# A change to a kernel

A Trainium2 kernel in raw Bass. Each change is traced through the code before it is run; then its result is given, and at the end why.

## The inputs

From the reference program:

~~~python
kernel_name = 'mk_conv_preact_d4_conv_nchw256_r4_e70b4d'
~~~

The reference program's inputs, by name, type and shape:

~~~text
x: float32 [16, 64, 56, 56]
L0_conv_W: float32 [64, 64]
L0_conv_b: float32 [64]
L1_conv_offset_w: float32 [27, 64, 3, 3]
L1_conv_offset_b: float32 [27]
L1_conv_dcn_w: float32 [64, 64, 3, 3]
L2_conv_w_i2s: float32 [64, 64]
L2_conv_b_i2s: float32 [64]
L2_conv_w_ih: float32 [256, 64]
L2_conv_b_ih: float32 [256]
L2_conv_b_hh: float32 [256]
L2_conv_k0: float32 [64, 64]
L2_conv_k1: float32 [64, 64]
L2_conv_b_s2s: float32 [64]
L3_conv_w_conv: float32 [64, 64, 3, 3]
L3_conv_w_p: float32 [18, 64, 3, 3]
L3_conv_b_p: float32 [18]
L3_conv_w_m: float32 [9, 64, 3, 3]
L3_conv_b_m: float32 [9]
L3_conv_w_ad: float32 [3, 64, 3, 3]
L3_conv_b_ad: float32 [3]
~~~

## The kernel

This version passes the check below. Parts that the changes do not touch are left out, as marked.

~~~python
import numpy as np
from contextlib import ExitStack
import concourse.bass as bass
from concourse import mybir
F32 = mybir.dt.float32
I32 = mybir.dt.int32
U32 = mybir.dt.uint32
ALU = mybir.AluOpType
ACT = mybir.ActivationFunctionType
P = 128
C = 64
H = W = 56
PIX = H * W
NCH = 7
CH = PIX // NCH
ROWS = CH // W
QT = -(-PIX // P)
QLAST = PIX - (QT - 1) * P
TAPS = 9
TPC = 2 * CH // P
PW = W + 2
TJ = 26
TROWS = TJ * P
PREPS = NCH + 1
GPW = (ROWS * PREPS + 2) * PW
STEPS = H + W - 1
SLOTS = STEPS + 1
GN_EPS = 1e-5
NORM_EPS = 1e-12
S_BUFS = 2
A_BUFS = 5
G_BUFS = 4
def column_ap(base, offset, dims):
    return bass.AP(base.tensor, base.offset + offset, [list(base.ap[0])] + [list(d) for d in dims])
def wait_apart(eng, sem, value):
    eng.wait_ge(sem, value)
    eng.nop(nofuse=True)
class Count:
    def __init__(self, i, per):
        self.i, self.per, self.n = i, per, 0
    def __call__(self):
        self.n += 1
        return self.i * self.per + self.n
class Norm:
    OWN = NCH + 3
    def __init__(self, sem, sb, name):
        self.moments_ready = sem(name + "_moments_ready")
        self.group_ready = sem(name + "_group_ready")
        self.var_ready = sem(name + "_var_ready")
        self.std_ready = sem(name + "_std_ready")
        self.stats = sb(name + "_stats", [P, NCH, 6])
        self.mv = sb(name + "_mv", [P, 2])
        self.moments = sb(name + "_moments", [P, 2])
        self.group = sb(name + "_group", [P, 2])
        self.negvar = sb(name + "_negvar", [P, 1])
        self.std = sb(name + "_std", [P, 1])
        self.rstd = sb(name + "_rstd", [P, 1])
    def vector(self, v, i, x, psum, own, own_sem):
# ... lines 59 to 65 left out
        v.scalar_tensor_tensor(out=self.moments[:, 1:2], in0=self.mv[:, 0:1], scalar=self.mv[:, 0:1],
                               in1=self.mv[:, 1:2], op0=ALU.mult, op1=ALU.add).then_inc(self.moments_ready, 1)
        v.wait_ge(self.group_ready, i + 1)
        v.tensor_copy(self.group[:, :], psum).then_inc(own_sem, 1)
# ... lines 70 to 75 left out
    def tensor(self, pe, i, psum, pair_mean):
        pe.wait_ge(self.moments_ready, 2 * i + 2)
        pe.matmul(psum, pair_mean, self.moments[:, :], start=True, stop=True).then_inc(self.group_ready, 1)
    def scalar(self, act, i, eps):
        act.wait_ge(self.var_ready, i + 1)
        act.activation(self.std[:, :], self.negvar[:, :], ACT.Sqrt, bias=eps, scale=-1.0).then_inc(self.std_ready, 1)
def store_skewed(eng, xs, i, d, sk, stored):
    for a in (0, 1):
        dst = xs[:, d * C:(d + 1) * C, bass.ds(2 * i + a, 1), :].rearrange("t c a r -> c t (a r)")
        eng.dma_start(dst, sk[a * C:(a + 1) * C, :].rearrange("p (t r) -> p t r", r=H)).then_inc(stored, 16)
def diagonals(sk):
    return column_ap(sk, 0, [[H + 1, H], [H, W]])
def sampled_layer(nc, sem, PS, K, tag, x, xin, hs, out, tables, groups, taps, adaptive, pairs, att=None, xs=None):
    NB = 1 if att else 2
    with ExitStack() as ctx:
        def sb(name, shape, dt=F32):
            return ctx.enter_context(nc.sbuf_tensor(tag + name, shape, dt))
        def sm(name):
            return sem(tag + name)
        CT = TPC * TAPS
        X = [sb(f"x{n}", [P, PIX]) for n in range(NB)]
        GP = [sb(f"gp{n}", [P, GPW]) for n in range(NB)]
        IU = [sb(f"iu{n}", [P, PREPS * CT], U32) for n in range(NB)]
        W4 = (sb("corner_w", [P, 4 * CT])[:, :] if att else PS[:, 6, 0:4 * CT]).rearrange("p (r q) -> p r q", q=4)
        ST = sb("sampleT", [P, 5, 2 * CH])
        GB = sb("gathered", [P, G_BUFS, TAPS, 4 * C])
        TS = sb("table_rows", [P, 2, 2, 2 * P])
        OW = sb("ow", [P, TAPS, C])
        OB = sb("ob", [C, 1])
        WK = sb("wk", [P, 5, C])
        S = sb("sample", [P, 2, TAPS * C])
        DRAIN = sb("drain", [P, 1])
        OM = sb("om", [C, C + CH + C])
        OMT = sb("omT", [P, TPC, 32])
        POS, FF, GT, LO, HI = (sb(n, [P, 2, TPC, TAPS]) for n in ("pos", "floor", "gt", "lo", "hi"))
        FI = sb("floor_i", [P, 2, TPC, TAPS], I32)
        MS, WL, WH = (sb(n, [P, TPC, TAPS]) for n in ("mask", "w_lo", "w_hi"))
        IX = sb("ix", [P, CT])
# ... lines 114 to 126 left out
        if att:
            XR = sb("x_res", [P, CH])
            XA = sb("x_att", [P, PIX])
            KEY = sb("key", [P, 2, PIX])
            VALS = sb("values", [P, PIX + QT * P])
            VAL = VALS[:, 0:PIX]
            VT = VALS[:, PIX:].rearrange("p (k c) -> p k c", c=P)
            assert SLOTS * H == 2 * PIX
            SK = [KEY[:, :, :].rearrange("p a f -> p (a f)"), VALS[:, 0:2 * PIX]]
            G = VT[:, :, :].rearrange("p k c -> p (k c)")[:, 0:PIX]
            AW = sb("weights", [P, A_BUFS, 2, CH])
            SQ, LEN, RLEN = (AW[:, 0], AW[:, 1]), AW[:, 2], AW[:, 3]
            SKG = AW[:, :, :, :].rearrange("p b a f -> p (b a f)")[:, 0:PIX]
# ... lines 140 to 143 left out
            WV = sb("wv", [P, P])
            BV = sb("bv", [P, 1])
            gna = Norm(lambda n: sm("att_" + n), sb, "att_gn")
            own_att = sm("own_att"); ga_ready = sm("ga_ready")
            val_mm = sm("val_mm"); sq_ready = sm("sq_ready"); len_mm = sm("len_mm")
            len_ready = sm("len_ready"); kv_ready = sm("kv_ready")
            vt_mm = sm("vt_mm"); vt_ready = sm("vt_ready")
            scores_ready = sm("scores_ready"); relu_done = sm("relu_done"); sum_done = sm("sum_done")
            squared = sm("squared")
            xin_ready = sm("xin_ready"); xin_stored = sm("xin_stored")
        else:
            HD = sb("h", [P, 2, STEPS * H])
            STAGE = sb("image_rows", [P, 2, 2 * P + PW])
            rows_staged = sm("rows_staged"); h_loaded = sm("h_loaded"); h_used = sm("h_used"); own_add = sm("own_add")
        ROW_BANK = 2 if att else 0
        EARLY = range(6)
        BESIDE = [range(6, 8), range(8, 10), range(10, 12), range(12, TJ // 2), (), (), ()]
        VG = -(-QT // 4)
        RG = TJ // 2
        OWN = 35 if adaptive else 10
        ZEROED = 3 + NB + (1 if att else 0)
        OWN_ATT = Norm.OWN + 2 * NCH
        W_DMAS = 4 * len(groups) + 2 + (4 if att else 0)
        BACK = [G_BUFS if t >= G_BUFS else (TPC if t + G_BUFS >= TPC else TPC - G_BUFS) for t in range(TPC)]
        USES = [len([t for t in range(TPC) if t % G_BUFS == b]) for b in range(G_BUFS)]
        assert 3 * TPC + 2 < QT
        def rounds(eng, prepare, body):
            if att:
                body(0, None, 0, None, None)
                with eng.Fori(1, pairs) as i:
                    body(i, i - 1, 0, (i - 1) * PREPS + 1, (i - 1, 0, (i - 1) * PREPS))
                body(None, pairs - 1, 0, (pairs - 1) * PREPS + 1, (pairs - 1, 0, (pairs - 1) * PREPS))
            else:
                prepare(0, 0, 0)
                with eng.Fori(0, pairs // 2 - 1) as u:
                    for b in (0, 1):
                        m = 2 * u + b
                        body(None, m, b, m * NCH + 1, (m + 1, 1 - b))
                m = pairs - 2
                body(None, m, 0, m * NCH + 1, (m + 1, 1))
                body(None, m + 1, 1, (m + 1) * NCH + 1, None)
        def keys(k):
            return P if k < QT - 1 else QLAST
        def by_chunk(eng, chunk):
            with eng.Fori(0, NCH if att else NCH - 1) as j:
                chunk(j, False)
            if not att:
                chunk(NCH - 1, True)
        block = ctx.enter_context(nc.Block())
        @block.sync
        def _(sp):
            sp.wait_ge(zeroed, ZEROED)
            for a in (0, 1):
# ... lines 197 to 202 left out
                if att:
                    sp.dma_start(WV[a * C:(a + 1) * C, a * C:(a + 1) * C], att[0]).then_inc(w_loaded, 16)
                    sp.dma_start(BV[a * C:(a + 1) * C, :], att[1]).then_inc(w_loaded, 16)
            sp.dma_start(WK[0:C, :, :], taps[0::2].rearrange("k c o -> c k o")).then_inc(w_loaded, 16)
            sp.dma_start(WK[C:P, 0:4, :], taps[1::2].rearrange("k c o -> c k o")).then_inc(w_loaded, 16)
            def load(src, i, to):
                sp.dma_start(to[:, :], src[bass.ds(i, 1)].rearrange("a p f -> (a p) f")).then_inc(x_loaded, 16)
            def load_h(i):
                for d in (0, 1):
                    for a in (0, 1):
                        src = hs[1:SLOTS, d, bass.ds((2 * i + a) * H, H), :].rearrange("t r c -> t (r c)")\
                            .rearrange("t (c r) -> c t r", c=C)
                        sp.dma_start(HD[a * C:(a + 1) * C, d, :].rearrange("p (t r) -> p t r", r=H), src)\
                            .then_inc(h_loaded, 16)
            def write_group(m, b, h, odd):
                g = 2 * h + odd
                wait_apart(sp, rows_ready, m * RG + g + 1)
                for a in (0, 1):
                    rows = tables[b][bass.ds(a * TROWS + g * 2 * P, 2 * P), :]
                    sp.dma_start(rows.rearrange("(j p) f -> p j f", p=P), TS[:, odd, :, a * P:(a + 1) * P])\
                        .then_inc(rows_stored[odd], 16)
            def table_complete(m):
                wait_apart(sp, rows_stored[0], (m + 1) * ((RG + 1) // 2) * 32)
                wait_apart(sp, rows_stored[1], (m + 1) * (RG // 2) * 32)
                sp.sem_inc(table_written, 1)
            def write_table(m, b):
                for g in range(RG):
                    write_group(m, b, g // 2, g % 2)
                table_complete(m)
            def prepare(m, b, q):
                load(x, m, X[b])
                load_h(m)
                write_table(m, b)
                wait_apart(sp, h_used, m + 1)
                load_h(m + 1)
            def body(i, m, b, q, nxt):
                if att:
# ... lines 240 to 245 left out
                    write_table(m, 0)
                    sp.dma_start(xin[bass.ds(m, 1)].rearrange("a p f -> (a p) f"), X[0][:, :]).then_inc(xin_stored, 16)
                    wait_apart(sp, xin_stored, 16 * m + 16)
                    if i is None:
                        wait_apart(sp, y_stored, 16 * NCH * m + 1)
                elif nxt:
# ... lines 252 to 254 left out
                    if not isinstance(n, int):
                        wait_apart(sp, h_used, n + 1)
                        load_h(n + 1)
                def chunk(j, last):
                    c = m * NCH + j
                    dst = out[bass.ds(m, 1), :, bass.ds(j * CH, CH)].rearrange("a p f -> (a p) f")
                    if att:
                        wait_apart(sp, y_stored, 16 * c + 1)
                        sp.dma_start(XR[:, :], xin[bass.ds(m, 1), :, bass.ds(j * CH, CH)].rearrange("a p f -> (a p) f"))\
                            .then_inc(xr_loaded, 16)
                        if i is None:
                            wait_apart(sp, skg_ready, j + 1)
                            sp.dma_start(X[0][:, :], out[bass.ds(j, 1)].rearrange("a p f -> (a p) f")).then_inc(sk_loaded, 16)
                    elif nxt:
                        write_group(n, nb, j, 0)
                        if last:
                            table_complete(n)
                        else:
                            write_group(n, nb, j, 1)
                    wait_apart(sp, y_ready, c + 2)
                    if not att:
                        wait_apart(sp, y_stored, 16 * c + 1)
                    sp.dma_start(dst, XR[:, :] if att else X[b][:, bass.ds(j * CH, CH)]).then_inc(y_stored, 16)
                    if att and i is None:
                        wait_apart(sp, left_ready, j + 1)
                        store_skewed(sp, xs, j, 0, SK[0], left_stored)
                        wait_apart(sp, right_ready, j + 2)
                        store_skewed(sp, xs, j, 1, SK[1], right_stored)
# ... lines 283 to 289 left out
        def _(pool):
# ... lines 291 to 312 left out
            def body(i, m, b, q, nxt):
# ... lines 314 to 316 left out
                for j in range(NCH):
                    c = m * NCH + j
                    wait_apart(pool, coords_ready, q + j + 1)
                    for t in range(TPC):
# ... lines 321 to 324 left out
                        for k in range(TAPS):
                            n = (j * TPC + t) * TAPS + k
                            ix = IU[b][:, n:n + 1]
                            pool.indirect_dma_start(GB[:, g, k, :], None, tables[b],
                                                    bass.IndirectOffsetOnAxis(ap=ix, axis=0)).then_inc(gathered[g], 16)
            rounds(pool, lambda m, b, q: None, body)
        @block.tensor
        def _(pe):
            pe.wait_ge(w_loaded, 16 * W_DMAS)
            pe.wait_ge(zeroed, ZEROED)
            def offsets(q, jj, b):
                for k in range(TAPS):
                    win = column_ap(GP[b][:, :], (k // 3) * PW + k % 3 + jj * (ROWS * PW), [[PW, ROWS], [1, W]])
                    mm = pe.matmul(PS[0:C, 7, 0:CH], OW[:, k, :], win, start=(k == 0), stop=(k == TAPS - 1))
                mm.then_inc(om_mm, 1)
            def turn_offsets(q):
                wait_apart(pe, om_ready, q + 1)
                for s in range(8):
                    px = s * P if s < 4 else (s - 1) * P - CH
                    mm = pe.transpose(PS[:, 5, s * C:(s + 1) * C], OM[:, C + px:C + px + P], K.ident[0:C, 0:C])
                mm.then_inc(omT_mm, 1)
            def prepare_norm(m):
                gn.tensor(pe, m, PS[:, 7, 0:2], K.pair_mean[:, :])
                wait_apart(pe, g_ready, m + 2)
            def turn_rows(src, odd):
                for jj in (0, 1):
                    for h in (0, 1):
                        o = PS[:, ROW_BANK + odd, jj * 2 * P:(jj + 1) * 2 * P].rearrange("p (a h c) -> p a h c", a=2, h=2)[:, :, h, :]
                        mm = pe.transpose(o, src[:, jj * P + h * PW:(jj + 1) * P + h * PW], K.ident[:, :])
                mm.then_inc(rows_mm, 1)
            def prepare(m, b, q):
                prepare_norm(m)
                for g in range(RG):
                    turn_group(m, b, g)
                offsets(q, 0, b)
                turn_offsets(q)
                wait_apart(pe, omT_ready, q + 1)
            def prepare_both(m, b, q, i):
                prepare_norm(m)
                for g in EARLY:
                    turn_group(m, b, g)
                offsets(q, 0, b)
                turn_offsets(q)
                wait_apart(pe, omT_ready, q + 1)
                prepare_attention(i, lambda j: [turn_group(m, b, g) for g in BESIDE[j]])
            def turn_group(m, b, g):
                if g >= 2:
                    wait_apart(pe, rows_ready, m * RG + g - 1)
                turn_rows(GP[b][:, 2 * g * P:], g % 2)
                if g == RG - 1:
                    wait_apart(pe, rows_ready, (m + 1) * RG)
            def prepare_attention(i, beside=None):
                gna.tensor(pe, i, PS[:, 7, 0:2], K.pair_mean[:, :])
                pe.wait_ge(ga_ready, i + 1)
                for j in range(-1, NCH):
                    if j + 1 < NCH:
                        if j >= 1:
                            pe.wait_ge(sq_ready, i * NCH + j)
                        pe.matmul(PS[:, 5 - (j + 1) % 2, 0:CH], WV[:, :], G[:, (j + 1) * CH:(j + 2) * CH],
                                  start=True, stop=True).then_inc(val_mm, 1)
                    if j < 0:
                        continue
# ... lines 387 to 389 left out
                    for a in (0, 1):
                        mm = pe.matmul(PS[:, a, 0:CH], K.image_ones[:, :], SQ[j % 2][:, a, :], start=True, stop=True)
                    mm.then_inc(len_mm, 1)
                    if beside:
                        beside(j)
                wait_apart(pe, kv_ready, (i + 1) * NCH)
                for g in range(VG):
                    if g >= 2:
                        wait_apart(pe, vt_ready, i * VG + g - 1)
                    for k in range(4 * g, min(4 * g + 4, QT)):
                        mm = pe.transpose(PS[0:keys(k), 2 + g % 2, (k % 4) * P:(k % 4 + 1) * P],
                                          VAL[:, k * P:k * P + keys(k)], K.ident[:, :])
                    mm.then_inc(vt_mm, 1)
                wait_apart(pe, vt_ready, (i + 1) * VG)
            def scores(c, j, k):
                wait_apart(pe, relu_done, c * QT + 1 + max(k - 1, 0))
                for a in (0, 1):
                    r = slice(a * C, (a + 1) * C)
                    mm = pe.matmul(PS[0:keys(k), 2 * (k % S_BUFS) + a, 0:CH], KEY[r, 0, k * P:k * P + keys(k)],
                                   KEY[r, 0, j * CH:(j + 1) * CH], start=True, stop=True)
                mm.then_inc(scores_ready, 1)
            def add_values(c, k):
                if k == 0:
                    pe.wait_ge(xin_ready, c + 1)
                wait_apart(pe, squared, c * QT + k + 1)
                n = keys(k)
                for a in (0, 1):
                    mm = pe.matmul(PS[a * C:(a + 1) * C, 4, 0:CH], VT[0:n, k, a * C:(a + 1) * C],
                                   AW[0:n, k % A_BUFS, a, :], start=(k == 0), stop=(k == QT - 1),
                                   skip_group_check=True)
                mm.then_inc(sum_done, 1)
            def turn_samples(c, t, q):
                if t == 0:
                    pe.wait_ge(omT_ready, q + 1)
                pe.wait_ge(samples_ready, c * TPC + t + 1 + TPC)
                pe.wait_ge(samplesT_ready, c * TPC + t + 1)
                for s in range(5):
                    n = P if s < 4 else C
                    mm = pe.transpose(PS[0:n, 5 + 2 * (s // 4), (s % 4) * P:(s % 4 + 1) * P],
                                      S[:, t % 2, s * P:s * P + n], K.ident[:, :])
                mm.then_inc(samplesT_mm, 1)
            def apply_taps(c):
                pe.wait_ge(samplesT_ready, (c + 1) * TPC + 1)
                pe.wait_ge(y_ready, c + 1)
                for a in (0, 1):
                    for s in range(5):
                        n = P if s < 4 else C
                        mm = pe.matmul(PS[a * C:(a + 1) * C, 7, 0:CH], WK[0:n, s, :], ST[0:n, s, a * CH:(a + 1) * CH],
                                       start=(s == 0), stop=(s == 4), skip_group_check=True)
                mm.then_inc(conv_done, 1)
            def sampling_chunk(m, b, q, nxt, j, last):
                if nxt or not last:
                    pe.wait_ge(y_ready, m * NCH + j + 1)
                    offsets(q + j, 0 if last else j + 1, nxt[1] if last else b)
                    turn_offsets(q + j)
                for t in range(TPC):
                    turn_samples(m * NCH + j, t, q + j if nxt or not last else q + j - 1)
                    if att and t == TPC - 2:
                        gns.tensor(pe, j, PS[:, 0, 0:2], K.pair_mean[:, :])
                    odd = (t - 2) // 2
                    if nxt and (t == 2 or t == 4 and not last):
                        wait_apart(pe, rows_ready, nxt[0] * RG + 2 * j + odd)
                        if last:
                            turn_rows(GP[nxt[1]][:, 2 * (RG - 1) * P:], odd)
                        else:
                            wait_apart(pe, rows_staged, (nxt[0] - 1) * (RG - 1) + 2 * j + odd + 1)
                            turn_rows(STAGE[:, odd], odd)
                apply_taps(m * NCH + j)
            def body(i, m, b, q, nxt):
# ... lines 459 to 472 left out
                else:
                    for j in range(NCH):
                        scores(i * NCH + j, j, 0)
                        for k in range(QT):
# ... lines 477 to 480 left out
                            if m is not None and k == 0:
                                pe.wait_ge(y_ready, m * NCH + j + 1)
                                offsets(q + j, j + 1, b)
                            if m is not None and k == 2:
# ... lines 485 to 492 left out
        def _(act):
            act.wait_ge(w_loaded, 16 * W_DMAS)
            act.wait_ge(zeroed, ZEROED)
            def take_offsets(q):
                act.wait_ge(om_mm, q + 1)
                act.wait_ge(omT_mm, q + 1)
                act.activation(OM[:, C:C + CH], PS[0:C, 7, 0:CH], ACT.Identity, bias=OB[:, :]).then_inc(om_ready, 1)
            def take_turned(q):
                act.wait_ge(omT_mm, q + 2)
                act.wait_ge(coords_ready, q + 1)
                o = PS[:, 5, :].rearrange("p (s a f) -> p s a f", s=8, a=2)
                act.activation(OMT[:, 0:3, :], o[:, 0:3, 0, :], ACT.Copy)
                act.activation(OMT[0:C, 3, :], o[0:C, 3, 0, :], ACT.Copy)
                act.activation(OMT[C:P, 3, :], o[C:P, 4, 1, :], ACT.Copy)
                act.activation(OMT[:, 4:7, :], o[:, 5:8, 1, :], ACT.Copy).then_inc(omT_ready, 1)
                act.wait_ge(omT_ready, q + 1)
                act.activation(MS[:, :, :], OMT[:, :, 18:27], ACT.Sigmoid).then_inc(sig_ready, 1)
                if adaptive:
                    act.activation(AD[:, :, :], OMT[:, :, 27:30], ACT.Sigmoid).then_inc(sig_ready, 1)
            def take_rows(m, h, odd):
                g = 2 * h + odd
                act.wait_ge(rows_mm, m * RG + g + 1)
                if not (isinstance(g, int) and g < 2):
                    act.wait_ge(rows_stored[odd], (m * ((RG + 1 - odd) // 2) + h) * 32)
                act.activation(TS[:, odd, :, :], PS[:, ROW_BANK + odd, :].rearrange("p (j f) -> p j f", j=2), ACT.Copy)\
                    .then_inc(rows_ready, 1)
            def prepare(m, b, q):
                gn.scalar(act, m, K.gn_eps[:, :])
                for g in range(RG):
                    take_rows(m, g // 2, g % 2)
                take_offsets(q)
                take_turned(q)
            def prepare_both(m, b, q, i):
                gn.scalar(act, m, K.gn_eps[:, :])
                for g in EARLY:
                    take_rows(m, g // 2, g % 2)
                take_offsets(q)
                take_turned(q)
                prepare_attention(i, lambda j: [take_rows(m, g // 2, g % 2) for g in BESIDE[j]])
# ... lines 532 to 560 left out
            def relu(c, k):
                n = keys(k)
                act.wait_ge(scores_ready, c * QT + k + 1)
                act.wait_ge(sum_done, c * QT + k + 1)
                act.activation(AW[0:n, k % A_BUFS], PS[0:n, 2 * (k % S_BUFS):2 * (k % S_BUFS) + 2, 0:CH],
                               ACT.Relu).then_inc(relu_done, 1)
                act.wait_ge(relu_done, c * QT + k + 2)
                act.activation(AW[0:n, k % A_BUFS], AW[0:n, k % A_BUFS], ACT.Square).then_inc(squared, 1)
            def evict_samples(c, t):
                if t == 0:
                    act.wait_ge(conv_done, c + 1)
                act.wait_ge(samplesT_mm, c * TPC + t + 3)
                act.activation(ST[:, 0:4, t * P:(t + 1) * P], PS[:, 5, :].rearrange("p (s f) -> p s f", s=4), ACT.Copy)
                act.activation(ST[0:C, 4, t * P:(t + 1) * P], PS[0:C, 7, 0:P], ACT.Copy).then_inc(samplesT_ready, 1)
            def sampling_chunk(m, b, q, nxt, j, last):
                if nxt or not last:
                    take_offsets(q + j)
                    take_turned(q + j)
                if nxt and not last:
                    for odd in (0, 1):
                        act.activation(STAGE[:, odd, :], GP[nxt[1]][:, bass.ds((4 * j + 2 * odd) * P, 2 * P + PW)], ACT.Copy)\
                            .then_inc(rows_staged, 1)
                for t in range(TPC):
                    evict_samples(m * NCH + j, t)
                    if att and t == TPC - 2:
                        gns.scalar(act, j, K.gn_eps[:, :])
                        act.wait_ge(sk_zeroed, 2)
                        act.wait_ge(skg_ready, j + 2)
                        act.wait_ge(right_stored, 32 * j + 1)
                        act.activation(diagonals(SK[1]), SKG.rearrange("p (h w) -> p h w", h=H)[:, :, ::-1], ACT.Copy)\
                            .then_inc(right_ready, 1)
                    if nxt and (t == 2 or t == 4 and not last):
                        take_rows(nxt[0], j, (t - 2) // 2)
# ... lines 594 to 620 left out
        def _(v):
# ... lines 622 to 624 left out
            def normalize_for_sampling(m, b):
# ... lines 626 to 629 left out
                else:
                    v.wait_ge(x_loaded, 16 * m + 16)
                    v.wait_ge(h_loaded, 64 * m + 64)
                    xv = xb[:, :].rearrange("p (h w) -> p h w", h=H)
                    v.tensor_tensor(xv, xv, column_ap(HD[:, 0, :], 0, [[H + 1, H], [H, W]]), ALU.add).then_inc(own_add, 1)
                    v.wait_ge(own_add, m + 1)
                    low = xv[:, 1:H, ::-1]
                    v.tensor_tensor(low, low, column_ap(HD[:, 1, :], 0, [[H + 1, H - 1], [H, W]]), ALU.add)\
                        .then_inc(h_used, 1)
                    v.wait_ge(h_used, m + 1)
                gn.vector(v, m, xb, PS[:, 7, 0:2], own, own_gn)
                inner = column_ap(GP[b][:, :], PW + 1, [[PW, H], [1, W]])
                v.tensor_scalar(inner, xb[:, :].rearrange("p (h w) -> p h w", h=H), gn.group[:, 0:1], gn.rstd[:, :],
                                ALU.subtract, ALU.mult).then_inc(g_ready, 1)
            def own_step(own, ins):
                ins.then_inc(own_dve, 1)
                v.wait_ge(own_dve, own())
            def place(q, jj, own):
                tiles = slice(0, TPC) if isinstance(jj, int) else bass.ds(jj * TPC, TPC)
                did = lambda ins: own_step(own, ins)
                v.wait_ge(omT_ready, q + 1)
                for s in (0, 1):
                    ins = v.tensor_tensor(POS[:, s], K.base[:, s, tiles, :], OMT[:, :, s * TAPS:(s + 1) * TAPS], ALU.add)
                did(ins)
                v.wait_ge(sig_ready, (q + 1) * (2 if adaptive else 1))
                if adaptive:
                    did(v.tensor_scalar(AD2[:, :, :], AD[:, :, :], -1.0, 1.0, ALU.mult, ALU.add))
                    did(v.tensor_scalar(AD[:, :, :], AD2[:, :, :], -0.5, 4.0, ALU.add, ALU.mult))
                    did(v.tensor_scalar(AD2[:, :, :], AD2[:, :, :], 2.0, None, ALU.mult))
                    py, px = POS[:, 0], POS[:, 1]
                    did(v.tensor_tensor(py[:, :, 0:3], py[:, :, 0:3], AD2[:, :, :], ALU.subtract))
                    did(v.tensor_tensor(py[:, :, 6:9], py[:, :, 6:9], AD2[:, :, :], ALU.add))
                    for r in range(3):
                        left, right = px[:, :, 3 * r:3 * r + 1], px[:, :, 3 * r + 2:3 * r + 3]
                        did(v.tensor_tensor(left, left, AD2[:, :, 0:1], ALU.subtract))
                        did(v.tensor_tensor(right, right, AD2[:, :, 2:3], ALU.add))
                        mk = MS[:, :, 3 * r:3 * r + 3]
                        did(v.tensor_tensor(mk, mk, AD[:, :, :], ALU.mult))
                    did(v.tensor_scalar(POS[:, :], POS[:, :], -1.0, float(PW), ALU.max, ALU.min))
                    did(v.tensor_copy(FI[:, :], POS[:, :]))
                    did(v.tensor_copy(FF[:, :], FI[:, :]))
                    did(v.tensor_tensor(GT[:, :], FF[:, :], POS[:, :], ALU.is_gt))
                    did(v.tensor_tensor(FF[:, :], FF[:, :], GT[:, :], ALU.subtract))
                    did(v.tensor_tensor(FF[:, :], FF[:, :], POS[:, :], ALU.subtract))
                    did(v.tensor_scalar(GT[:, :], POS[:, :], 1.0, None, ALU.is_lt))
                    did(v.tensor_scalar(LO[:, :], POS[:, :], float(PW - 2), None, ALU.is_gt))
                    did(v.tensor_tensor(GT[:, :], GT[:, :], LO[:, :], ALU.add))
                    did(v.tensor_tensor(FF[:, :], FF[:, :], GT[:, :], ALU.mult))
                    did(v.tensor_tensor(POS[:, :], POS[:, :], FF[:, :], ALU.add))
                did(v.tensor_scalar(POS[:, :], POS[:, :], 0.0, float(PW - 1), ALU.max, ALU.min))
            def split(own):
                did = lambda ins: own_step(own, ins)
                did(v.tensor_copy(FI[:, :], POS[:, :]))
                did(v.tensor_copy(FF[:, :], FI[:, :]))
                did(v.tensor_tensor(GT[:, :], FF[:, :], POS[:, :], ALU.is_gt))
                did(v.tensor_tensor(FF[:, :], FF[:, :], GT[:, :], ALU.subtract))
                did(v.tensor_scalar(FF[:, :], FF[:, :], float(PW - 2), None, ALU.min))
                did(v.tensor_tensor(HI[:, :], POS[:, :], FF[:, :], ALU.subtract))
                did(v.tensor_scalar(LO[:, :], HI[:, :], -1.0, 1.0, ALU.mult, ALU.add))
            def index_rows(jj, b, own):
                rows = slice(0, CT) if isinstance(jj, int) else bass.ds(jj * CT, CT)
                flat = "p t k -> p (t k)"
                own_step(own, v.scalar_tensor_tensor(out=IX[:, :], in0=FF[:, 0].rearrange(flat), scalar=float(PW),
                                                     in1=FF[:, 1].rearrange(flat), op0=ALU.mult, op1=ALU.add))
                v.tensor_tensor(IU[b][:, rows], IX[:, :], K.image_row[:, :], ALU.add)
                v.tensor_tensor(WL[:, :, :], LO[:, 1], MS[:, :, :], ALU.mult)
                v.tensor_tensor(WH[:, :, :], HI[:, 1], MS[:, :, :], ALU.mult).then_inc(coords_ready, 1)
                assert own.n == OWN, (own.n, OWN)
            def positions(q, jj, b):
                own = Count(q, OWN)
                place(q, jj, own)
                split(own)
                index_rows(jj, b, own)
            def corner_weights(c, q):
                v.wait_ge(coords_ready, q + 2)
                flat = "p t k -> p (t k)"
                for n, (yw, xw) in enumerate(((LO, WL), (HI, WL), (LO, WH), (HI, WH))):
                    ins = v.tensor_tensor(W4[:, :, n], yw[:, 0].rearrange(flat), xw[:, :, :].rearrange(flat), ALU.mult)
                ins.then_inc(corners_ready, 1)
                v.wait_ge(corners_ready, c + 1)
            def normalize_for_attention(i):
                own = Count(i, OWN_ATT)
                v.wait_ge(x_loaded, 16 * i + 16)
                gna.vector(v, i, XA, PS[:, 7, 0:2], own, own_att)
                v.tensor_scalar(G[:, :], XA[:, :], gna.group[:, 0:1], gna.rstd[:, :], ALU.subtract, ALU.mult)\
                    .then_inc(ga_ready, 1)
                return own
            def keys_and_values(i, own):
                for j in range(NCH):
                    px = slice(j * CH, (j + 1) * CH)
                    v.wait_ge(len_ready, i * NCH + j + 1)
                    v.tensor_scalar(RLEN[:, :, :], LEN[:, :, :], NORM_EPS, None, ALU.max).then_inc(own_att, 1)
                    v.wait_ge(own_att, own())
                    v.reciprocal(RLEN[:, :, :], RLEN[:, :, :]).then_inc(own_att, 1)
                    v.wait_ge(own_att, own())
                    for a in (0, 1):
                        r = slice(a * C, (a + 1) * C)
                        v.tensor_tensor(KEY[r, 0, px], G[r, px], RLEN[r, 0, :], ALU.mult)
                    v.tensor_tensor(VAL[:, px], VAL[:, px], RLEN[:, 1, :], ALU.mult).then_inc(kv_ready, 1)
            def weigh_corners(c, t):
                g = t % G_BUFS
                v.wait_ge(gathered[g], (c * USES[g] + t // G_BUFS + 1) * 16 * TAPS)
                g4 = GB[:, g].rearrange("p k (q c) -> p (k q) c", q=4)
                w4 = W4[:, t * TAPS:(t + 1) * TAPS, :].rearrange("p k q -> p (k q)")\
                    .unsqueeze(2).to_broadcast([P, 4 * TAPS, C])
                v.tensor_tensor(g4, g4, w4, ALU.mult).then_inc(weighed, 1)
            def add_columns(c, t):
                gx = GB[:, t % G_BUFS]
                v.wait_ge(weighed, (c * TPC + t) * 2 + 2)
                v.tensor_tensor(gx[:, :, 0:P], gx[:, :, 0:P], gx[:, :, P:2 * P], ALU.add).then_inc(weighed, 1)
            def add_rows(c, t):
                gx = GB[:, t % G_BUFS]
                v.wait_ge(weighed, (c * TPC + t) * 2 + 3)
                v.wait_ge(samplesT_mm, c * TPC + t + (1 if t else 2))
                v.tensor_tensor(S[:, t % 2].rearrange("p (k c) -> p k c", c=C), gx[:, :, 0:C], gx[:, :, C:P], ALU.add)\
                    .then_inc(samples_ready, 1)
            def skew_pair(j):
                v.wait_ge(sk_loaded, 16 * j + 16)
                gns.vector(v, j, X[0], PS[:, 0, 0:2], Count(j, Norm.OWN), own_sk)
                v.wait_ge(right_ready, j + 1)
                v.tensor_scalar(SKG, X[0][:, :], gns.group[:, 0:1], gns.rstd[:, :], ALU.subtract, ALU.mult)\
                    .then_inc(skg_ready, 1)
                v.wait_ge(skg_ready, j + 2)
                v.wait_ge(left_stored, 32 * j + 1)
                v.tensor_copy(diagonals(SK[0]), SKG.rearrange("p (h w) -> p h w", h=H)).then_inc(left_ready, 1)
            def finish_sampling(c, j, b):
                v.wait_ge(conv_done, c + 2)
                if att:
                    v.wait_ge(xr_loaded, 16 * c + 16)
                res = XR[:, :] if att else X[b][:, bass.ds(j * CH, CH)]
                v.tensor_tensor(res, res, PS[:, 7, 0:CH], ALU.add).then_inc(y_ready, 1)
            def finish_attention(c, j):
                v.wait_ge(sum_done, c * QT + QT + A_BUFS)
                px = bass.ds(j * CH, CH)
                v.tensor_tensor(X[0][:, px], XA[:, px], PS[:, 4, 0:CH], ALU.add).then_inc(xin_ready, 1)
            def prepare(m, b, q):
                normalize_for_sampling(m, b)
                positions(q, 0, b)
            def body(i, m, b, q, nxt):
                if nxt:
                    normalize_for_sampling(nxt[0], nxt[1])
                if i is not None:
                    own_a = normalize_for_attention(i)
                if nxt and att:
                    positions(nxt[2], 0, nxt[1])
                if i is not None:
                    keys_and_values(i, own_a)
                    if m is not None:
                        wait_apart(v, xin_stored, 16 * i)
                elif att:
                    v.memset(SK[0], 0.0).then_inc(sk_zeroed, 1)
                    v.memset(SK[1], 0.0).then_inc(sk_zeroed, 1)
                    v.wait_ge(sk_zeroed, 2)
                def chunk(j, last):
                    for k in range(3 * TPC):
                        if m is not None:
                            c, t = m * NCH + j, k // 3
                            if k == 3 * (TPC - 1) and att and i is None:
                                skew_pair(j)
                            if k == 0:
                                corner_weights(c, q + j - 1)
                            to = (j + 1, b) if not last else (0, nxt[1]) if nxt else None
                            if to and k == 6:
                                own = Count(q + j, OWN)
                                place(q + j, to[0], own)
                            if to and k == 8:
                                split(own)
                            if to and k == 10:
                                index_rows(*to, own)
                            if k % 3 == 0:
                                weigh_corners(c, t)
                            elif k % 3 == 1:
                                add_columns(c, t)
                            else:
                                add_rows(c, t)
                    if i is not None:
                        finish_attention(i * NCH + j, j)
                    if m is not None:
                        finish_sampling(m * NCH + j, j, b)
                by_chunk(v, chunk)
            rounds(v, prepare, body)
def skew(nc, sem, PS, K, x2, xs, pairs):
    with ExitStack() as ctx:
        def sb(name, shape, dt=F32):
            return ctx.enter_context(nc.sbuf_tensor("k_" + name, shape, dt))
        X = sb("x", [P, PIX])
        G = sb("g", [P, PIX])
        SK = sb("skewed", [P, 2, SLOTS * H])
        gn = Norm(lambda n: sem("k_" + n), sb, "gn")
        zeroed = sem("k_zeroed"); x_loaded = sem("k_x_loaded"); own_dve = sem("k_own_dve")
        g_ready = sem("k_g_ready"); left_ready = sem("k_left_ready"); right_ready = sem("k_right_ready")
        left_stored = sem("k_left_stored"); right_stored = sem("k_right_stored")
        block = ctx.enter_context(nc.Block())
        @block.sync
        def _(sp):
            with sp.Fori(0, pairs) as i:
                sp.wait_ge(g_ready, i + 1)
                sp.dma_start(X[:, :], x2[bass.ds(i, 1)].rearrange("a p f -> (a p) f")).then_inc(x_loaded, 16)
                sp.wait_ge(left_ready, i + 1)
                store_skewed(sp, xs, i, 0, SK[:, 0, :], left_stored)
            sp.wait_ge(left_stored, 32 * pairs + 1)
            sp.wait_ge(right_stored, 32 * pairs + 1)
        @block.gpsimd
        def _(pool):
            pool.memset(SK[:, 1, :], 0.0).then_inc(zeroed, 1)
            pool.sem_inc(g_ready, 1)
            pool.sem_inc(right_ready, 1)
            pool.sem_inc(left_stored, 1)
            pool.sem_inc(right_stored, 1)
            pool.wait_ge(zeroed, 2)
            with pool.Fori(0, pairs) as i:
                pool.wait_ge(g_ready, i + 2)
                wait_apart(pool, right_stored, 32 * i + 1)
                pool.tensor_copy(diagonals(SK[:, 1, :]), G[:, :].rearrange("p (h w) -> p h w", h=H)[:, :, ::-1]).then_inc(right_ready, 1)
        @block.tensor
        def _(pe):
            with pe.Fori(0, pairs) as i:
                gn.tensor(pe, i, PS[:, 7, 0:2], K.pair_mean[:, :])
        @block.scalar
        def _(act):
            with act.Fori(0, pairs) as i:
                gn.scalar(act, i, K.gn_eps[:, :])
                act.wait_ge(right_ready, i + 2)
                store_skewed(act, xs, i, 1, SK[:, 1, :], right_stored)
        @block.vector
        def _(v):
            v.memset(SK[:, 0, :], 0.0).then_inc(zeroed, 1)
            v.wait_ge(zeroed, 2)
            with v.Fori(0, pairs) as i:
                own = Count(i, Norm.OWN)
                v.wait_ge(x_loaded, 16 * i + 16)
                gn.vector(v, i, X, PS[:, 7, 0:2], own, own_dve)
                v.wait_ge(right_ready, i + 1)
                v.tensor_scalar(G[:, :], X[:, :], gn.group[:, 0:1], gn.rstd[:, :], ALU.subtract, ALU.mult)\
                    .then_inc(g_ready, 1)
                v.wait_ge(g_ready, i + 2)
                v.wait_ge(left_stored, 32 * i + 1)
                v.tensor_copy(diagonals(SK[:, 0, :]), G[:, :].rearrange("p (h w) -> p h w", h=H)).then_inc(left_ready, 1)
def lstm(nc, sem, PS, K, xs, hs, wts, images):
    with ExitStack() as ctx:
        def sb(name, shape, dt=F32):
            return ctx.enter_context(nc.sbuf_tensor("l_" + name, shape, dt))
        def sm(name):
            return sem("l_" + name)
        COLS = images * H
        HALF = COLS // 2
        KT = COLS // P
        assert COLS % P == 0
        PAIRS = ((0, 2), (1, 3))
        ORDER = (0, 2, 1, 3)
        ROW = (slice(0, C), slice(C, P))
        WI = sb("w_i2s", [C, C]); IM = sb("i2s_mask", [C, C]); WT = sb("w_ihT", [C, 4 * C])
        WTD = sb("w_ihT_twice", [C, 4, P]); KK = sb("k01", [C, 2, C]); L = sb("lhs", [C, 3, 2, C])
        BI = sb("b_in", [C, 2]); BS = sb("b_sum", [C, 1]); BG = sb("b_gates", [P, 2, 4]); GBIAS = sb("gate_bias", [P, 4])
        A = sb("gate_weights", [P, 2, 4, 2, C])
        R = sb("x_and_h", [P, 2, 2, COLS + 1])
        HB = sb("h", [P, 2, COLS + 1])
        CT = sb("c", [P, COLS])
        GS = sb("gates", [P, 2, 4, HALF])
        TC = sb("tanh_c", [P, 2, HALF])
        HT = sb("hT", [P, 2, KT, P])
# ... lines 891 to 909 left out
            def load(u, b):
                for d in (0, 1):
                    sp.dma_start(R[ROW[d], b, d, 0:COLS], xs[bass.ds(2 * u + b, 1), ROW[d]]
                                 .rearrange("t p a r -> (t p) (a r)")).then_inc(x_loaded[b], 16)
            def store(u, b):
                sp.wait_ge(hT_ready, 2 * u + b + 3)
                for d in (0, 1):
                    sp.dma_start(hs[bass.ds(2 * u + b, 1), d].rearrange("t (k p) c -> p (t k) c", p=P),
                                 HT[:, b, :, d * C:(d + 1) * C]).then_inc(h_stored[b], 16)
# ... lines 919 to 930 left out
        def _(pool):
            pool.memset(R[:, :, :, :], 0.0).then_inc(zeroed, 1)
            pool.memset(HB[:, :, :], 0.0).then_inc(zeroed, 1)
            pool.memset(CT[:, :], 0.0).then_inc(zeroed, 1)
            pool.memset(A[:, :, :, :, :], 0.0).then_inc(zeroed, 1)
            pool.sem_inc(gate_ready, 4)
            pool.sem_inc(hT_mm, 1)
            pool.sem_inc(hT_ready, 2)
            pool.sem_inc(h_ready, 2)
            pool.sem_inc(h_kept, 2)
            pool.sem_inc(h_stored[0], 1)
            pool.sem_inc(h_stored[1], 1)
        @block.tensor
        def _(pe):
# ... lines 945 to 947 left out
            for g in range(4):
                mm = pe.matmul(PS[:, 3, g:g + 1], WTD[:, g, :], BS[:, :], start=True, stop=True)
            mm.then_inc(prep_mm, 1)
            pe.wait_ge(prep, 7)
            with pe.Fori(0, SLOTS // 2) as u:
                for b in (0, 1):
                    t = 2 * u + b
                    pe.wait_ge(x_loaded[b], 32 * u + 32)
                    for half in (1, 0):
# ... lines 957 to 959 left out
                        for p in (0, 1):
# ... lines 961 to 968 left out
                            for d in (0, 1):
# ... lines 970 to 972 left out
                                mt = pe.matmul(PS[ROW[d], turned, 0:HALF], A[ROW[1 - d], d, turned, 1, :],
                                               R[ROW[1 - d], b, d, lo + 1:lo + 1 + HALF], start=False, stop=True,
                                               skip_group_check=True)
                            mm.then_inc(gate_mm, 1)
                            mt.then_inc(gate_mm, 1)
                    pe.wait_ge(h_kept, t * 2 + 2)
                    pe.wait_ge(hT_ready, t + 1)
                    for k in range(KT):
                        mm = pe.transpose(PS[:, 4 + 2 * b + k // 4, (k % 4) * P:(k % 4 + 1) * P],
                                          HB[:, b, k * P:(k + 1) * P], K.ident[:, :])
                    mm.then_inc(hT_mm, 1)
        @block.scalar
        def _(act):
            act.wait_ge(prep, 7)
            with act.Fori(0, SLOTS // 2) as u:
                for b in (0, 1):
                    t = 2 * u + b
                    for n, half in enumerate((1, 0)):
# ... lines 991 to 996 left out
                        act.wait_ge(c_ready, t * 2 + n + 1)
                        act.activation(TC[:, half, :], CT[:, lo:lo + HALF], ACT.Tanh).then_inc(tanh_ready, 1)
                    act.wait_ge(hT_mm, t + 2)
                    act.wait_ge(h_stored[b], 32 * u + 1)
# ... lines 1001 to 1006 left out
        def _(v):
# ... lines 1008 to 1012 left out
            ins.then_inc(prep, 1)
            v.tensor_tensor(BS[:, :], BI[:, 0:1], BI[:, 1:2], ALU.add).then_inc(prep, 1)
            v.tensor_tensor(GBIAS[:, :], BG[:, 0, :], BG[:, 1, :], ALU.add).then_inc(prep, 1)
            for a in (0, 1):
                v.tensor_copy(WTD[:, :, a * C:(a + 1) * C], WT[:, :].rearrange("o (g c) -> o g c", g=4)).then_inc(prep, 1)
# ... lines 1018 to 1025 left out
            v.wait_ge(prep, 6)
            v.tensor_tensor(GBIAS[:, :], GBIAS[:, :], PS[:, 3, 0:4], ALU.add).then_inc(prep, 1)
            with v.Fori(0, SLOTS // 2) as u:
                for b in (0, 1):
                    t = 2 * u + b
                    for n, half in enumerate((1, 0)):
                        lo = half * HALF
                        c = CT[:, lo:lo + HALF]
                        G = GS[:, half]
# ... lines 1035 to 1038 left out
                        v.wait_ge(own_dve, (t * 2 + n) * 2 + 2)
                        v.tensor_tensor(c, c, G[:, 2, :], ALU.add).then_inc(c_ready, 1)
                        v.wait_ge(gate_ready, t * 8 + n * 4 + 4 + 4)
                        v.wait_ge(tanh_ready, t * 2 + n + 1)
# ... lines 1043 to 1051 left out
def program(nc, d, out, images):
# ... lines 1053 to 1055 left out
    def dram(name, shape):
        return nc.dram_tensor(name, shape, F32, kind="Internal").ap()
# ... lines 1058 to 1062 left out
    def by_pair(t):
        return t.rearrange("(i a) c f -> i (a c) f", a=2)
    with ExitStack() as ctx:
        def sem(name):
            return ctx.enter_context(nc.semaphore(name))
        def sb(name, shape, dt=F32):
            return ctx.enter_context(nc.sbuf_tensor(name, shape, dt))
        PS = ctx.enter_context(nc.psum_tensor("PS", [P, 8, 512], F32))
        K = Consts()
# ... lines 1072 to 1080 left out
            def _(sp):
                for t, name in ((K.ident, "ident"), (K.image_ones, "image_ones"), (K.pair_mean, "pair_mean"),
                                (K.gn_eps, "gn_eps"), (K.image_row, "image_row")):
                    sp.dma_start(t[:, :], d[name]).then_inc(const_loaded, 16)
                sp.dma_start(K.base[:, :, :, :], d["base"]).then_inc(const_loaded, 16)
                sp.wait_ge(const_loaded, 96)
# ... lines 1087 to 1113 left out
def kernel(**inputs):
# ... lines 1115 to 1118 left out
    def conv_w(w):
        return w.reshape(w.shape[0], C, TAPS).transpose(1, 2, 0)
    def taps(w):
        return w.reshape(C, C, TAPS).transpose(2, 1, 0)
    def col(b):
        return b.reshape(-1, 1)
# ... lines 1125 to 1141 left out
    for name, a in data.items():
        a = np.ascontiguousarray(a)
        arrays[f"in_{name}_dram"] = a
        args[name] = nc.dram_tensor(f"in_{name}_dram", a.shape, mybir.dt.from_np(a.dtype), kind="ExternalInput").ap()
    out = nc.dram_tensor("out_0_dram", (images, C, PIX), F32, kind="ExternalOutput").ap()
# ... lines 1147 to 1150 left out
~~~

## The check

Each version is built for the chip and then run in the instruction-level simulator with its race detector on. The run must end, and the outputs must be finite and agree with the reference within bounds. A version can fail by a data race, a semaphore race, a deadlock, NaN or inf, wrong values, a read of memory that it has not written, or a refusal by the build. The simulator fills memory that was never written with NaN and refuses most reads of bytes that still belong to an earlier tile.

## Change 1, to the kernel above

~~~diff
--- before.py
+++ after.py
@@ -158,6 +158,7 @@
         ROW_BANK = 2 if att else 0
         EARLY = range(6)
         BESIDE = [range(6, 8), range(8, 10), range(10, 12), range(12, TJ // 2), (), (), ()]
+        CONV_BANK = 7 if att else 2
         VG = -(-QT // 4)
         RG = TJ // 2
         OWN = 35 if adaptive else 10
@@ -434,12 +435,13 @@
                 for a in (0, 1):
                     for s in range(5):
                         n = P if s < 4 else C
-                        mm = pe.matmul(PS[a * C:(a + 1) * C, 7, 0:CH], WK[0:n, s, :], ST[0:n, s, a * CH:(a + 1) * CH],
+                        mm = pe.matmul(PS[a * C:(a + 1) * C, CONV_BANK, 0:CH], WK[0:n, s, :], ST[0:n, s, a * CH:(a + 1) * CH],
                                        start=(s == 0), stop=(s == 4), skip_group_check=True)
                 mm.then_inc(conv_done, 1)
             def sampling_chunk(m, b, q, nxt, j, last):
                 if nxt or not last:
-                    pe.wait_ge(y_ready, m * NCH + j + 1)
+                    if att:
+                        pe.wait_ge(y_ready, m * NCH + j + 1)
                     offsets(q + j, 0 if last else j + 1, nxt[1] if last else b)
                     turn_offsets(q + j)
                 for t in range(TPC):
@@ -757,7 +759,7 @@
                 if att:
                     v.wait_ge(xr_loaded, 16 * c + 16)
                 res = XR[:, :] if att else X[b][:, bass.ds(j * CH, CH)]
-                v.tensor_tensor(res, res, PS[:, 7, 0:CH], ALU.add).then_inc(y_ready, 1)
+                v.tensor_tensor(res, res, PS[:, CONV_BANK, 0:CH], ALU.add).then_inc(y_ready, 1)
             def finish_attention(c, j):
                 v.wait_ge(sum_done, c * QT + QT + A_BUFS)
                 px = bass.ds(j * CH, CH)
@@ -789,6 +791,8 @@
                             if k == 0:
                                 corner_weights(c, q + j - 1)
                             to = (j + 1, b) if not last else (0, nxt[1]) if nxt else None
+                            if not att and k == 6 and not (isinstance(j, int) and j == 0):
+                                finish_sampling(c - 1, j - 1, b)
                             if to and k == 6:
                                 own = Count(q + j, OWN)
                                 place(q + j, to[0], own)
@@ -804,9 +808,15 @@
                                 add_rows(c, t)
                     if i is not None:
                         finish_attention(i * NCH + j, j)
-                    if m is not None:
+                    if m is not None and (att or last):
                         finish_sampling(m * NCH + j, j, b)
-                by_chunk(v, chunk)
+                if att:
+                    by_chunk(v, chunk)
+                else:
+                    chunk(0, False)
+                    with v.Fori(1, NCH - 1) as j:
+                        chunk(j, False)
+                    chunk(NCH - 1, True)
             rounds(v, prepare, body)
 def skew(nc, sem, PS, K, x2, xs, pairs):
     with ExitStack() as ctx:
~~~

### Trace

1. The hunks, in order.
- Hunk 1 adds `CONV_BANK = 7 if att else 2`.
- Hunk 2 sends `apply_taps` output to `PS[.., CONV_BANK, 0:CH]`. It also keeps `pe.wait_ge(y_ready, m * NCH + j + 1)` before `offsets` only under `att`.
- Hunk 3 makes `finish_sampling` read `PS[:, CONV_BANK, 0:CH]`.
- Hunk 4, without attention, calls `finish_sampling(c - 1, j - 1, b)` at k == 6 of the following chunk.
- Hunk 5 leaves the tail `finish_sampling` to `att or last`. Without attention it replaces `by_chunk(v, chunk)` on the vector engine by `chunk(0, False)`, `Fori(1, NCH - 1)` and `chunk(NCH - 1, True)`. So j is the Python integer 0, then a register over 1..5, then the integer 6.

2. Bank 2 without attention. Does another user of the bank exist in that layer? `ROW_BANK` is 0, so `turn_rows` uses banks 0 and 1. `turn_offsets` uses bank 5, `offsets` bank 7, and `turn_samples` `5 + 2 * (s // 4)`, which is 5 or 7. The group statistics use `PS[:, 7, 0:2]`. Scores, lengths and value transposes in banks 0 to 5 belong to attention. The printed lines give bank 2 to nobody else. `res` is a tensor in SBUF with one PSUM input beside it, which the Trainium skill's PSUM page allows. Each half of the output is 448 fp32 in one bank, started with `start=(s == 0)`.

3. The removed wait. Can `offsets` now overwrite bank 7 while someone still reads it? Before chunk j's `offsets`, the same PE queue ran `apply_taps(c - 1)`, which waits `samplesT_ready >= c*TPC + 1`. That covers the last `evict_samples` read of `PS[0:C, 7, 0:P]`. The convolution result no longer sits in bank 7. `take_offsets` reads bank 7 and increments `om_ready`, which `turn_offsets` waits for. Bank 5 is covered by the same `samplesT_ready` count.

4. Reuse of bank 2. `apply_taps(c)` keeps `pe.wait_ge(y_ready, c + 1)`, and SP's store of chunk c waits `y_ready >= c + 2`, so `y_ready` is one ahead and c + 1 means that chunk c-1 is finished. The vector engine finishes c-1 at k == 6 of chunk c, after `conv_done >= c + 1`. So write after read is ordered.

5. Deadlock through the delay. At c = 1, does the vector engine reach k == 6 without needing `apply_taps(1)`? `add_rows` t = 0 waits `samplesT_mm >= 7 + 2`, and t = 1 waits `>= 7 + 2`. `evict_samples` waits `c * TPC + t + 3` for its own turn, so that semaphore starts at 2 and both waits are met by the seven turns of chunk 0. At k == 6 `conv_done >= 2` comes from `apply_taps(0)`, which needs `y_ready >= 1`. The finish then raises `y_ready` to 2 and releases `apply_taps(1)`. For c = 6 the same holds, then the tail finishes 6 itself. SP's store of chunk j waits longer, but its `write_group` calls for j come before that wait, so the row stores that `take_rows` needs in chunk j+1 have been issued. No cycle appears.

6. Indices of the delayed finish. For register j the slice is `bass.ds((j-1) * CH, CH)`, with j = 1 giving chunk 0 and j = 5 giving chunk 4. For integer 6 it is chunk 5, then 6 at the tail. Each of 0..6 is finished once; j = 0 is skipped by the `isinstance` test. The numbering of `y_ready` holds.

7. The peeled first trip. What does an integer j do further down? In `chunk(0, False)`, `to = (j + 1, b)` is `(1, b)` with an integer 1. `place` has `tiles = slice(0, TPC) if isinstance(jj, int) else bass.ds(jj * TPC, TPC)`. So chunk 1 is placed with base tiles 0..6 rather than 7..13. `index_rows` has `rows = slice(0, CT) if isinstance(jj, int) else bass.ds(jj * CT, CT)`. CT is 7 * 9 = 63, so it writes `IU[b][:, 0:63]`, where columns 63:126 are meant. Formerly j was a register in all trips but the last, where `to[0]` is 0, so an integer always meant chunk 0. The peel breaks that.

8. Who reads `IU[b][:, 0:63]` at that time? Pool, in chunk 0, reads `n = (j * TPC + t) * TAPS + k`, columns 0..62, as the offsets of its indirect DMAs. TPC is 7 and there are four `GB` slots, so t = 4, 5, 6 need slots freed by the vector engine's own chunk 0. Pool's slot wait is in a left-out line; the slots for t = 4, 5 and 6 are those of t = 0, 1 and 2, whose last vector use is at k = 2, 5 and 8.
The vector engine writes the index columns at k == 10. By then it has waited `gathered[g]` only for t = 0..3, the last at k = 9. The wait for t = 4 comes at k = 12, after the write. So columns 36..62, belonging to t = 4..6, are written with no wait on Pool's reads of them.

9. Could something else order those accesses? `index_rows` waits only `own_dve`; `place` waits `omT_ready` and `sig_ready`, which come from PE and ACT work on the offsets. `turn_offsets` for this round is issued before any `turn_samples` of chunk 0, so those carry nothing from gathers t = 4..6. `finish_sampling` is skipped for j = 0. The `gathered` counts of t = 4..6 are waited on only later. Pool's `coords_ready, q + j + 1` wait passed before chunk 0's gathers and does not cover this second write. Under the register form, j = 0 wrote columns 63:126 while Pool read 0:63, so the ranges were disjoint and no wait was needed.

10. Further consequence. Pool's chunk 1 reads columns 63:126, which no printed line has written for the first image with this buffer. The simulator would refuse that read, unless a left-out line fills them. If they were defined, the gather would still use stale or wrong rows. This comes after the `coords_ready` increment that follows the overwrite, so it is met later. The register trips from j = 1 write columns 126:189 onward as before.

11. Weighing. The bank move, the removed wait and the delayed finish close. The peeled integer trip does not: `index_rows` overwrites chunk 0's indices while Pool's later gathers of chunk 0 still read them, in the first image processed. No path orders the two on any schedule, and the conflict stands before the unwritten columns are used and before a wrong value reaches the output. The forecast is a data race on `IU`, with the read of unwritten indices as the nearest alternative.

Verdict before the run: it fails with a data race (chance of passing: 3 in 100).

### Result

The version failed with a data race.

~~~text
RaceCondition: Single-core race (core 0)
WRITE(d_iu0) without proper synchronization with prior op READ(d_iu0) that updates d_gathered0 to 160, but this WRITE only waited on d_gathered0 >= 144.
Prior Instruction I-11611 :  PL DMACopy out=[dt.float32@d_gathered_set:[[9216, 128], [1, 256]]] in=[dt.float32@table0_set:[[128, 6656], [1, 128]], dt.uint32@d_iu0_set+36:[[504, 128], [1, 1]], R[Pool_last_index_11609]] queue=qPoolDynamic mode=Copy oob_is_err=True cce_op=AluOpType.bypass single_packet=False ant_dge_precooked=False  update:S[d_gathered0]+=16
Current Instruction I-20603 : DVE TensorTensor wait:S[d_own_dve]>=R[DVE_tmp_20600] out=[dt.uint32@d_iu0_set:[[504, 128], [1, 63]]] in=[dt.float32@d_ix_set:[[63, 128], [1, 63]], dt.float32@image_row_set:[[63, 128], [1, 63]]] op=AluOpType.add 
~~~

## Trying a fix

Steps 7 to 9 found this fault. Write I-20603 covers 63 columns of `d_iu0` from column 0; read I-11611, at offset 36, is t = 4's first tap. Its increment makes `d_gathered0` 160, beyond the awaited 144. Integer `jj` must select its own columns in `index_rows` and tiles in `place`.

~~~diff
--- before.py
+++ after.py
@@ -648,5 +648,5 @@
                 v.wait_ge(own_dve, own())
             def place(q, jj, own):
-                tiles = slice(0, TPC) if isinstance(jj, int) else bass.ds(jj * TPC, TPC)
+                tiles = slice(jj * TPC, (jj + 1) * TPC) if isinstance(jj, int) else bass.ds(jj * TPC, TPC)
                 did = lambda ins: own_step(own, ins)
                 v.wait_ge(omT_ready, q + 1)
@@ -690,5 +690,5 @@
                 did(v.tensor_scalar(LO[:, :], HI[:, :], -1.0, 1.0, ALU.mult, ALU.add))
             def index_rows(jj, b, own):
-                rows = slice(0, CT) if isinstance(jj, int) else bass.ds(jj * CT, CT)
+                rows = slice(jj * CT, (jj + 1) * CT) if isinstance(jj, int) else bass.ds(jj * CT, CT)
                 flat = "p t k -> p (t k)"
                 own_step(own, v.scalar_tensor_tensor(out=IX[:, :], in0=FF[:, 0].rearrange(flat), scalar=float(PW),
~~~

The peeled chunk now places tiles 7..13 and writes index columns 63..125, disjoint from the columns 0..62 that Pool reads. Integer 0 selects the same slices as before. No count or space changes. The remaining risk is a fault hidden behind this one, in the delayed finish or in the removed `y_ready` wait, where left-out PE and SP lines might matter; the printed waits close both. Chance of passing: 88 in 100.

The patched version passed the check.

The pass shows the race gone and no second fault behind it; the patched version was not run on a chip. The slice in `index_rows` is the one that removes the reported race. The slice in `place` gives chunk 1 its own part of `K.base`, which is a matter of values, not of order. The patch cures the fault by giving chunk 1 its own columns and tiles, adds no wait, and gives up nothing of the change. The `place` hunk was not run alone. Keeping trip 0 in a register loop on the vector engine would be another place to mend, but the `isinstance(j, int)` test that skips the delayed finish for j = 0 would then need another form; this was not run.

## Why change 1 failed

The deciding rule comes from the code and the message: a write by the vector engine must be ordered after a prior read of the same bytes by Pool's DMA, directly or through a chain of waits, or it must go to other bytes. Before the change the second held, because j = 0 was a register and `bass.ds(jj * CT, CT)` gave disjoint columns.

A chip would be harmed: engines run independently by the Trainium skill's overview, and the code alone sends chunk 1's indices to the wrong columns.

The trace in hindsight. The forecast of a data race on `IU` was right. Steps 7 and 8 decided it, and both hold: the integer test, then the columns that Pool still reads for t = 4 to 6. The patched version keeps the bank move, the delayed finish and the dropped `y_ready` wait, so the conclusions of steps 2 to 6 are borne out in the simulator only. Step 8 set Pool's slot wait aside as left out, and did not need it. The use of the unwritten columns 63 to 125 of step 10 was not reported in the failing run, which stopped at the race; the patched version writes them for chunk 1.

To carry over. When a loop's first trip is peeled so that a register index becomes a Python integer, check every `isinstance(jj, int)` branch the index reaches for a fixed slice that assumed the integer meant 0, and compare that slice with the one that the register form selects, and with the columns still being read.
